# A change to a kernel

A Trainium2 kernel in raw Bass. Each change is traced through the code before it is run; then its result is given, and at the end why.

## The inputs

From the reference program:

~~~python
kernel_name = 'mk_seq_postln_d1_jaxref_r8_7ab0b0'
_drawn_inputs = setup_inputs
def setup_inputs(seed: int=0):
    np.random.seed(seed)
    _w = jnp.asarray
    def _L0_attn_setup():
        import jax, jax.numpy as jnp
        import numpy as np
        import math
        HIDDEN = 128
        HEADS = 16
        HEAD = HIDDEN // HEADS
        B, N = (2, 256)
        NEG_INF = -10000.0
        key = jax.random.key(seed)
        k1, k2, k3, k4, k5 = jax.random.split(key, 5)
        s = 1.0 / math.sqrt(HIDDEN)
        return {'encodings': jax.random.normal(k1, (B, N, HIDDEN), dtype=jnp.float32), 'attn_w': jax.random.uniform(k2, (3 * HIDDEN, HIDDEN), minval=-s, maxval=s, dtype=jnp.float32), 'attn_b': jax.random.uniform(k3, (3 * HIDDEN,), minval=-s, maxval=s, dtype=jnp.float32), 'out_w': jax.random.uniform(k4, (HIDDEN, HIDDEN), minval=-s, maxval=s, dtype=jnp.float32), 'out_b': jax.random.uniform(k5, (HIDDEN,), minval=-s, maxval=s, dtype=jnp.float32)}
    _L0_attn_in = _L0_attn_setup()
    def _L0_ffn_setup():
        import jax, jax.numpy as jnp
        import numpy as np
        INT8_MAX = 127.0
        def _absmax_scale(x, axes):
            amax = jnp.max(jnp.abs(x), axis=axes, keepdims=True)
            return jnp.maximum(amax, 1e-12) / INT8_MAX
        key = jax.random.key(seed)
        k1, k2 = jax.random.split(key)
        lhs = jax.random.normal(k1, (4, 1024, 128), dtype=jnp.float32)
        rhs = jax.random.normal(k2, (128, 128), dtype=jnp.float32)
        return {'lhs': lhs, 'rhs': rhs}
    _L0_ffn_in = _L0_ffn_setup()
    _d = {'L0_attn_encodings': _L0_attn_in['encodings'], 'L0_attn_attn_w': _L0_attn_in['attn_w'], 'L0_attn_attn_b': _L0_attn_in['attn_b'], 'L0_attn_out_w': _L0_attn_in['out_w'], 'L0_attn_out_b': _L0_attn_in['out_b'], 'L0_ffn_rhs': _L0_ffn_in['rhs']}
    _x0 = _d['L0_attn_encodings']
    _d['L0_attn_encodings'] = jax.random.normal(jax.random.fold_in(jax.random.key(seed), 1), (16, 256, 128), dtype=_x0.dtype)
    del _x0
    return _d
def setup_inputs(seed=0):
    import zlib
    import numpy as np
    out = dict(_drawn_inputs(seed))
    spreads = {}
    factors = {}
    for name, (base, spread) in spreads.items():
        noise = np.random.default_rng([zlib.crc32(name.encode()), seed]).standard_normal(out[name].shape)
        drawn = base * np.exp(spread * noise) if base else spread * noise
        out[name] = jnp.asarray(drawn.astype(out[name].dtype))
    for name, factor in factors.items():
        out[name] = (out[name] * factor).astype(out[name].dtype)
    return out
~~~

## The kernel

This version passes the check below. Parts that the changes do not touch are left out, as marked.

~~~python
import concourse.bass as bass
from concourse import mybir
from contextlib import ExitStack
F32 = mybir.dt.float32
BF16 = mybir.dt.bfloat16
ACT = mybir.ActivationFunctionType
ALU = mybir.AluOpType
AX = mybir.AxisListType
NBATCH, TOK, DIM = 16, 256, 128
HEADS, HD = 16, 8
PAIRS = HEADS // 2
# ... lines 12 to 22 stand in the diff
SCALE = float(HD) ** -0.5
MASKED = -1e30
MAGIC = 12582912.0
INT8_MAX = 127.0
EPS = 1e-5
# ... lines 28 to 34 stand in the diff
        return [(p0 + j, 0, TOK * j) for j in range(2)]
# ... lines 36 to 47 stand in the diff
    return range(-4, NBATCH + 3)
def phases(phase, before={}):
    for b in every_phase():
        if b in before:
            before[b]()
        phase(b)
# ... lines 54 to 63 left out
ACT_AT = ring_places(lambda b, u: ("exp", b, u), ACT_EXTRAS)
DVE_AT = ring_places(lambda b, u: ("max", *max_unit(b, u)), DVE_EXTRAS)
def build_program(nc, x, xt, wqkv_t, bqkv, wo_t, bo, rhs_t, out):
    ctx = ExitStack()
    with ctx:
        def sb(name, shape, dt=F32):
            return ctx.enter_context(nc.sbuf_tensor(name, shape, dt))
        def ps(name, shape, dt=F32):
            return ctx.enter_context(nc.psum_tensor(name, shape, dt))
        def sem(name):
            return ctx.enter_context(nc.semaphore(name))
# ... lines 75 to 77 left out
        bias = sb("bias", [128, 3])
# ... lines 79 to 94 left out
        warm = sb("warm", [128, 512], BF16)
# ... lines 96 to 99 left out
        qk_f = sb("qk_f", [128, 2, TOK])
        qk_rest = sb("qk_rest", [128, 2, TOK])
        qk_parts = [sb(f"qk_parts{i}", [128, PARTS, 2, TOK], BF16) for i in range(2)]
        part = [[qk_parts[i][:, n, :, :] for n in range(PARTS)] for i in range(2)]
        q_move = [sb(f"q_move{i}", [128, PAIRS, TOK], BF16) for i in range(QK_RING)]
        k_stat = [sb(f"k_stat{i}", [128, PAIRS, 2, TOK], BF16) for i in range(QK_RING)]
        v_stat = [sb(f"v_stat{i}", [128, 4, PAIRS, 32]) for i in range(RING)]
        part_max = sb("part_max", [128, 3, PAIRS, 10])
        key_max = sb("key_max", [128, 64])
        shift = sb("shift", [128, 2, 32], BF16)
# ... lines 110 to 112 left out
        heads = sb("heads", [128, TILES, DIM])
# ... lines 114 to 117 left out
        zq = sb("zq", [128, TILES, DIM])
        zq_t = sb("zq_t", [128, TOK], BF16)
        zscale = sb("zscale", [128, 3, TILES])
        ffn = sb("ffn", [128, TILES, DIM])
        r = sb("r", [128, TILES, DIM])
        o = sb("o", [128, TILES, DIM])
# ... lines 124 to 131 stand in the diff
        w_in = sem("w_in")
        bias_in = sem("bias_in")
        wo_in = sem("wo_in")
        rhs_in = sem("rhs_in")
        pool_setup = sem("pool_setup")
        dve_setup = sem("dve_setup")
        pe_setup = sem("pe_setup")
        rows_set = sem("rows_set")
        act_setup = sem("act_setup")
        bias2_in = sem("bias2_in")
        wqk_ordered = sem("wqk_ordered")
        q0_cast = sem("q0_cast")
        k0_cast = sem("k0_cast")
        first_loaded = sem("first_loaded")
# ... lines 146 to 154 stand in the diff
        act_filled = sem("act_filled")
        act_emptied = sem("act_emptied")
        dve_filled = sem("dve_filled")
        dve_emptied = sem("dve_emptied")
        per = {}
        def signal(name, n=1):
            s = sem(name)
            per[name] = n
            return name, s
        pv_done = signal("pv_done", NPV)
# ... lines 165 to 171 stand in the diff
        rstd_made = signal("rstd_made", 4)
        z_made = signal("z_made", 2)
        zscale_made = signal("zscale_made", 3)
        zq_made = signal("zq_made", 2)
        r_made = signal("r_made")
        r_stats = signal("r_stats", 4)
        rstd2_made = signal("rstd2_made", 4)
        o_made = signal("o_made", 2)
        def wait(eng, sig, b, n=None):
            if real(b):
                eng.wait_ge(sig[1], per[sig[0]] * b + (per[sig[0]] if n is None else n))
        def wait_ring(eng, sems, b, each, n=1):
            if real(b):
# ... lines 185 to 191 stand in the diff
            elif real(b):
# ... lines 193 to 201 stand in the diff
                              qk_parts[0][64 * s:64 * s + 64, k_part, 1, :]).then_inc(first_loaded, 16)
# ... lines 203 to 217 stand in the diff
            sp.dma_start(rhst[:, :], rhs_t).then_inc(rhs_in, 16)
            for b in range(2, XT_RING):
                sp.dma_start(xt_in[b][:, :], xt[b]).then_inc(xt_loaded[b], 16)
            def load_xt(b):
                if not real(b) or b < XT_RING:
                    return
                wait_place(sp, act_emptied, ACT_AT, ("v", b - XT_RING))
                sp.dma_start(xt_in[b % XT_RING][:, :], xt[b]).then_inc(xt_loaded[b % XT_RING], 16)
            def load_x(b):
                if not real(b):
                    return
                wait(sp, xb_made, b - RING)
                sp.dma_start(x_in[b % RING][:, :, :],
                             x[b].rearrange("(t p) d -> p t d", p=128)).then_inc(x_loaded[b % RING], 16)
            def write_image(b, n):
# ... lines 233 to 261 stand in the diff
                wait_place(sp, dve_emptied, DVE_AT, ("shift", b))
                wait_place(sp, act_filled, ACT_AT, ("exp", b - QK_RING, NU - 1))
                for part in range(2):
                    row = SHIFT_ROW + 2 * part
                    sp.dma_start(q_move[b % QK_RING][row:row + 2, :, :].rearrange("s p (c q) -> s (p c) q", q=32),
                                 shift[:, part, :]).then_inc(shift_loaded, 16)
            def store(b):
                if not real(b):
                    return
# ... lines 271 to 317 stand in the diff
            done = [0]
            def step(ins):
                done[0] += 1
                ins.then_inc(pool_setup, 1)
                pool.wait_ge(pool_setup, done[0])
# ... lines 323 to 331 left out
            for half in range(2):
                m = causal[64 * half:64 * half + 64, :]
                step(pool.affine_select(out=m, in_=m, compare_op=ALU.is_gt, fill=0.0,
                                        base=0, pattern=[[-1, KB]], channel_multiplier=1))
            step(pool.memset(shift_on[:, :, :], 0.0))
# ... lines 337 to 343 stand in the diff
                    return
# ... lines 345 to 355 stand in the diff
                if not real(b):
                    return
                wait_ring(pool, x_loaded, b, 1)
                wait_place(pool, dve_emptied, DVE_AT, ("out", b - 1))
                pool.tensor_tensor(xb[:, :, :], x_in[b % RING][:, :, :],
                                   bo_sum[:, :].unsqueeze(1).to_broadcast([128, TILES, DIM]),
# ... lines 362 to 374 left out
            def add_residual(b):
                if not real(b):
                    return
                wait_place(pool, dve_emptied, DVE_AT, ("ffn", b))
                wait(pool, o_made, b - 1)
                pool.tensor_tensor(r[:, :, :], ffn[:, :, :], z[b % RING][:, :, :], ALU.add).then_inc(r_made[1], 1)
# ... lines 381 to 387 left out
                    pool.tensor_scalar(o[:, t, :], r[:, t, :], rstd[1][:, 0, t:t + 1], rstd[1][:, 1, t:t + 1],
                                       ALU.mult, ALU.add).then_inc(o_made[1], 1)
# ... lines 390 to 402 stand in the diff
            def exponentials(b, u):
                if not real(b):
                    return
                at = ACT_AT["exp", b, u]
                wait(act, pv_done, b - 1, PV_OF_UNIT[u] + 1)
                act.wait_ge(act_filled, at + 1)
                act.activation(probs[u][:, :], act_bank[at % ACT_BANKS][:, :], ACT.Exp,
                               scale=SCALE).then_inc(act_emptied, 1)
            def qk_from_psum(b, w):
                if not real(b):
# ... lines 413 to 430 stand in the diff
                at = ACT_AT["v", b]
                wait(act, pv_done, b - RING)
                act.wait_ge(act_filled, at + 1)
                for s in range(2):
                    half = slice(64 * s, 64 * s + 64)
                    src = act_bank[at % ACT_BANKS][half, 0:TOK].rearrange("k (b p i) -> k b p i", b=4, i=HD)
                    last = act.activation(v_stat[b % RING][half, :, :, 16 * s:16 * s + HD], src, ACT.Copy)
                last.then_inc(act_emptied, 1)
            def pv_from_psum(b):
                if not real(b):
                    return
                wait(act, pv_done, b)
                wait_place(act, dve_filled, DVE_AT, ("pv", b - 1))
                act.activation(heads_t[:, :, :], pv_bank[:, :, :], ACT.Copy).then_inc(pv_out[1], 1)
            def heads_from_psum(b):
                if not real(b):
                    return
                at = ACT_AT["heads", b]
                wait_place(act, dve_filled, DVE_AT, ("out", b - 1))
                act.wait_ge(act_filled, at + 1)
                act.activation(heads_d[:, :], act_bank[at % ACT_BANKS][:, 0:TOK], ACT.Copy).then_inc(act_emptied, 1)
            def norm1(b):
# ... lines 453 to 455 left out
                wait_place(act, dve_emptied, DVE_AT, ("ffn", b - RING))
# ... lines 457 to 459 left out
            def round_z(b):
# ... lines 461 to 463 left out
                wait_place(act, act_filled, ACT_AT, ("zq", b - 1))
# ... lines 465 to 467 left out
            def zq_from_psum(b):
# ... lines 469 to 471 left out
                wait_place(act, dve_filled, DVE_AT, ("ffn", b - 1))
                act.wait_ge(act_filled, at + 1)
                act.activation(zq_t[:, :], act_bank[at % ACT_BANKS][:, 0:TOK], ACT.Copy,
                               bias=-MAGIC).then_inc(act_emptied, 1)
            def zeros(out, cols):
                src = warm[:, :].bitcast(F32).unsqueeze(1).to_broadcast([128, cols // 256, 256])
                return act.activation(out.rearrange("r (a c) -> r a c", c=256), src, ACT.Copy)
            def first_qk():
                at = ACT_AT["q", 0]
                act.wait_ge(act_filled, at + 1)
                q = act_bank[at % ACT_BANKS][:, 0:TOK]
                act.activation(part[0][0][:, 0, :], q, ACT.Identity, bias=bias[:, 0:1]).then_inc(q0_cast, 1)
# ... lines 484 to 505 stand in the diff
                        at = 16 * s + HD
                        act.activation(v_stat[i][half, :, :, at:at + 1],
                                       warm[half, 0:32].rearrange("r (b p i) -> r b p i", b=4, i=1), ACT.Copy, bias=1.0)
            act.dma_start(wqkv[:, :, :], wqkv_t).then_inc(w_in, 16)
            act.wait_ge(warm_zeroed, 1)
            act.activation(table_taken[:, :], warm[:, 0:1], ACT.Exp).then_inc(warmed, 1)
            act.wait_ge(w_in, 16)
            act.activation(wqk[:, 0, :].rearrange("c (x p) -> c x p", p=PAIRS),
                           wqkv[:, 0, :].rearrange("c (p x) -> c x p", p=PAIRS), ACT.Copy).then_inc(wqk_ordered, 1)
            act.wait_ge(bias_in, 16)
            first_qk()
# ... lines 517 to 538 stand in the diff
                ins.then_inc(dve_setup, 1)
                dve.wait_ge(dve_setup, n)
            dve.memset(warm[:, :].bitcast(F32), 0.0).then_inc(warm_zeroed, 1)
            dve.memset(k_stat[0][:, :, :, :].bitcast(F32), 0.0).then_inc(rows_set, 1)
            dve.memset(part_max[:, :, :, :], MASKED).then_inc(rows_set, 1)
            dve.wait_ge(rows_set, 2)
            dve.wait_ge(w_in, 16)
            dve.tensor_copy(wqk[:, 1, :].rearrange("c (x p) -> c x p", p=PAIRS),
                            wqkv[:, 1, :].rearrange("c (p x) -> c x p", p=PAIRS)).then_inc(wqk_ordered, 1)
            def rhs_scales():
                dve.wait_ge(pool_setup, 10)
                dve.wait_ge(bias2_in, 16)
                step(dve.tensor_scalar(bv_all[:, :], ones[:, :], bias_in_order[:, 2:3], None, ALU.mult), 1)
                dve.wait_ge(rhs_in, 16)
                step(dve.tensor_reduce(rcol[:, 0:1], rhst[:, :], op=ALU.max, axis=AX.X, apply_absolute_value=True), 2)
                step(dve.tensor_scalar(rcol[:, 1:2], rcol[:, 0:1], 1e-12, 1.0 / INT8_MAX, ALU.max, ALU.mult), 3)
                step(dve.reciprocal(rcol[:, 2:3], rcol[:, 1:2]), 4)
            def set_up():
# ... lines 557 to 562 stand in the diff
                step(dve.tensor_copy(rhs_scale[:, :], pv_bank[:, 0, DIM:2 * DIM]), 9)
                dve.wait_ge(pe_setup, 3)
                dve.tensor_copy(rhs_q[:, :], pv_bank[:, 1, 0:64].bitcast(BF16)).then_inc(dve_setup, 1)
            def maxima(b, u):
                if not real(b):
                    return
                kind, p0 = UNITS[u]
                at = DVE_AT["max", b, u]
                first, last = ((0, 8), (2, 10), (4, 8))[kind]
# ... lines 572 to 577 left out
            def join_maxima(b):
                if not real(b):
                    return
                wait_place(dve, dve_emptied, DVE_AT, ("max", b, NU - 1))
                wait_place(dve, dve_filled, DVE_AT, ("shift", b - 1))
# ... lines 583 to 585 left out
                wait(dve, max_joined, b, 1)
                dve.tensor_tensor(by_pair[:, :, 6:8], by_pair[:, :, 6:8], part_max[:, 1, :, 8:10],
# ... lines 588 to 594 stand in the diff
                    return
                at = DVE_AT["shift", b]
                turned = dve_bank[at % DVE_BANKS]
                if step == 0:
# ... lines 599 to 601 left out
                elif step == 1:
# ... lines 603 to 605 left out
                    dve.tensor_copy(shift[:, 0, :], turned[:, 64:96]).then_inc(shift_made[1], 1)
                else:
                    wait(dve, shift_made, b, 2)
                    dve.tensor_tensor(shift[:, 1, :], turned[:, 64:96], shift[:, 0, :],
                                      ALU.subtract).then_inc(dve_emptied, 1)
            def normalise(b, step):
                if not real(b):
                    return
                at = DVE_AT["pv", b]
                cols = dve_bank[at % DVE_BANKS][:, :].rearrange("q (h c) -> q h c", c=16)
                if step == 0:
                    dve.wait_ge(dve_filled, at + 1)
                    dve.reciprocal(rden[:, :], cols[:, :, HD]).then_inc(rden_made[1], 1)
                else:
                    wait(dve, rden_made, b)
                    wait_place(dve, act_filled, ACT_AT, ("heads", b - 1))
                    dve.tensor_tensor(heads[:, :, :].rearrange("q t (h i) -> q (t h) i", i=HD), cols[:, :, 0:HD],
                                      rden[:, :].unsqueeze(2).to_broadcast([128, 32, HD]),
                                      ALU.mult).then_inc(dve_emptied, 1)
            def first_sum(b, step):
# ... lines 626 to 643 left out
            def scales(b, step):
                if not real(b):
                    return
                if step == 0:
                    wait(dve, z_made, b)
                    wait(dve, zq_made, b - 1)
                    wait_place(dve, dve_emptied, DVE_AT, ("ffn", b - 1))
# ... lines 651 to 659 left out
            def scale_ffn(b):
# ... lines 661 to 665 left out
                for t in range(TILES):
                    last = dve.scalar_tensor_tensor(out=ffn[:, t, :], in0=dve_bank[at % DVE_BANKS][:, t * DIM:(t + 1) * DIM],
# ... lines 668 to 670 left out
            def second_stats(b, step):
# ... lines 672 to 677 left out
                else:
                    wait(dve, r_stats, b, 2)
                    wait(dve, rstd2_made, b - 1)
# ... lines 681 to 713 stand in the diff
                dve.wait_ge(act_filled, at + 1)
                k = act_bank[at % ACT_BANKS][:, 0:TOK].rearrange("c (b k) -> c b k", b=4)
                k_first = part[0][0][:, 1, :].rearrange("c (k b) -> c b k", b=4)
                k_rest = qk_rest[:, 1, :].rearrange("c (k b) -> c b k", b=4)
# ... lines 718 to 736 stand in the diff
            def act_ring(name):
                at = ACT_AT[name]
                if at >= ACT_BANKS:
                    pe.wait_ge(act_emptied, at + 1 - ACT_BANKS)
# ... lines 741 to 746 left out
            def scores(b, u, bank, rows):
                kind, p0 = UNITS[u]
# ... lines 749 to 753 left out
                return pe.matmul(columns, identb[:, :],
                                 causal[:, :].unsqueeze(1).unsqueeze(1).to_broadcast([128, 2, 1 if kind == FULL else 2, KB]),
                                 start=False, stop=True, skip_group_check=True)
            def scores_for_max(b, u):
                if not real(b):
# ... lines 759 to 764 stand in the diff
                    return
                if u == 0:
# ... lines 767 to 774 stand in the diff
                if not real(b):
                    return
                us = PV_GROUPS[n]
                if n == 0:
                    wait(pe, pv_out, b - 1)
                    wait_place(pe, act_emptied, ACT_AT, ("v", b))
                wait_place(pe, act_emptied, ACT_AT, ("exp", b, us[-1]))
# ... lines 782 to 797 left out
            def project_qk(b, w):
                if not real(b):
                    return
                if w == 0:
                    wait_ring(pe, xt_loaded, b, 1)
                bank = act_ring(("qk"[w], b))
                pe.matmul(bank[:, 0:TOK], wqk[:, w, :], xt_in[b % XT_RING][:, :],
                          start=True, stop=True).then_inc(act_filled, 1)
# ... lines 806 to 816 left out
            def turn_pv(b):
                if not real(b):
                    return
                wait(pe, pv_out, b)
                bank = dve_ring(("pv", b))
                for t in range(TILES):
                    for g in range(2):
                        c = (2 * t + g) * 128
                        last = pe.transpose(bank[:, c:c + 128], heads_t[:, g, t * 128:(t + 1) * 128], ident[:, :])
                last.then_inc(dve_filled, 1)
            def turn_heads(b):
                if not real(b):
                    return
                wait_place(pe, dve_emptied, DVE_AT, ("pv", b))
# ... lines 831 to 834 left out
            def project_out(b):
                if not real(b):
                    return
                wait_place(pe, act_emptied, ACT_AT, ("heads", b))
                bank = dve_ring(("out", b))
                for t in range(TILES):
                    last = pe.matmul(bank[:, t * DIM:(t + 1) * DIM], heads_d[:, t * 128:(t + 1) * 128], wo[:, :],
                                     start=(t == 0), stop=True, skip_group_check=True)
                last.then_inc(dve_filled, 1)
# ... lines 844 to 851 left out
            def feed_forward(b):
                if not real(b):
                    return
                wait_place(pe, act_emptied, ACT_AT, ("zq", b))
# ... lines 856 to 860 left out
            def setup():
                pe.wait_ge(wo_in, 32)
                pe.wait_ge(dve_setup, 7)
                pe.matmul(pv_bank[:, 0, 0:DIM], bv_all[:, :], wo[:, :], start=True, stop=True).then_inc(pe_setup, 1)
                pe.matmul(pv_bank[:, 0, DIM:2 * DIM], ones[:, :], rhs_diag[:, :], start=True, stop=True).then_inc(pe_setup, 1)
                pe.wait_ge(dve_setup, 9)
                pe.transpose(pv_bank[:, 1, 0:64].bitcast(BF16), rhs_tq[:, :], identb[:, :]).then_inc(pe_setup, 1)
                pe.wait_ge(dve_setup, 10)
            def warm_up(n):
                pe.wait_ge(warm_zeroed, 1)
# ... lines 871 to 873 left out
            def phase(b):
                if b < -1:
                    project_qk(b + 4, 0)
                    project_qk(b + 4, 1)
# ... lines 878 to 913 stand in the diff
    from concourse.bass_utils import run_bass_kernel_spmd
    x = np.ascontiguousarray(L0_attn_encodings)
    w = np.asarray(L0_attn_attn_w).reshape(HEADS, 3, HD, DIM)
    b = np.asarray(L0_attn_attn_b).reshape(HEADS, 3, HD)
# ... lines 918 to 932 left out
~~~

## The check

Each version is built for the chip and then run in the instruction-level simulator with its race detector on. The run must end, and the outputs must be finite and agree with the reference within bounds. A version can fail by a data race, a semaphore race, a deadlock, NaN or inf, wrong values, a read of memory that it has not written, or a refusal by the build. The simulator fills memory that was never written with NaN and refuses most reads of bytes that still belong to an earlier tile. The race detector takes semaphore waits and drains, with what follows from them, as order. Queue order serves between TensorE's matmuls and transposes, except in the row-tile case below; on another engine it does not order a compute instruction's write after an earlier compute instruction's read, whatever the distance. It also counts as data races, when nothing orders them, two engines on one PSUM bank and 32-partition quadrant, reads included; two matmuls from different row tiles of one tiling mode into one bank and quadrant; and two Pool instructions in which different Q7 cores both read or both write the same 16 partitions, the cores being counted from each operand's start partition. A wait on an engine's compute instruction covers its earlier compute instructions. Most reads of SBUF or PSUM bytes last written under another tensor's name are refused, padding included.

## Change 1, to the kernel above

~~~diff
--- before.py
+++ after.py
@@ -12,11 +12,11 @@
 TILES = TOK // 128
 KB = 64
 PARTS = 3
-PRODUCTS = ((0, 0), (0, 1), (0, 2), (1, 0), (1, 1), (2, 0))
-GROUPS = (((0, 2), (0, 0)), ((0, 0), (1, 2)), ((1, 1), (0, 1)))
-assert sorted(p for q, k in GROUPS for p in zip(q, k)) == list(PRODUCTS)
-FIRST_LOADS, READS = 3 * len(PRODUCTS), 4 * len(GROUPS)
-SHIFT_ROW = 124
+PRODUCTS = ((0, 0), (2, 0), (0, 1), (0, 2), (1, 0), (1, 1))
+NPROD, ROWS = len(PRODUCTS), 2 * HD
+FIRST_LOADS, READS, WRITES = 3 * NPROD, NPROD, 2 * PARTS
+K_PLANE = ROWS * PAIRS * 2 * TOK
+LAST_ROW, SHIFT_ROW = NPROD * ROWS, 124
 DEPTH = SHIFT_ROW + 4
 FIRST_WARM, SECOND_WARM = 4, 8
 QK_RING, XT_RING, RING = 4, 4, 3
@@ -28,7 +28,7 @@
 FULL, ENDS, THIRD = 0, 1, 2
 UNITS = [(kind, 4 * g + o) for g in range(2) for kind, o in ((FULL, 0), (FULL, 2), (ENDS, 0), (ENDS, 2), (THIRD, 0))]
 NU = len(UNITS)
-LEAD = 8
+LEAD = 6
 def pieces(u):
     kind, p0 = UNITS[u]
     if kind == FULL:
@@ -36,12 +36,12 @@
     if kind == ENDS:
         return [(p0 + j, blk, TOK * j + at) for j in range(2) for blk, at in ((1, 0), (3, 3 * KB))]
     return [(p0 + j, 2, 2 * KB * j) for j in range(4)]
-PV_GROUPS = [(0, 1), (2, 3, 4), (5, 6), (7, 8, 9)]
+PV_GROUPS = [(u, u + 1) for u in range(0, NU, 2)]
 NPV = len(PV_GROUPS)
 PV_OF_UNIT = {u: n for n, us in enumerate(PV_GROUPS) for u in us}
 ACT_BANKS, DVE_BANKS = 4, 3
-ACT_EXTRAS = {0: [("v", 1)], 1: [("zq", -3)], 6: [("q", 4), ("k", 4)], 8: [("heads", -1)]}
-DVE_EXTRAS = {0: [("out", -2)], 4: [("ffn", -3)], 5: [("shift", 1), ("pv", -1)]}
+ACT_EXTRAS = {1: [("v", 1), ("zq", -3)], 3: [("q", 4)], 5: [("k", 4)], 7: [("heads", -1)]}
+DVE_EXTRAS = {4: [("ffn", -3)], 5: [("pv", -1), ("shift", 1)], 9: [("out", -1)]}
 def real(b):
     return 0 <= b < NBATCH
 def every_phase():
@@ -124,8 +124,10 @@
         stats = [sb(f"stats{n}", [128, TILES, 6]) for n in range(2)]
         moments = [sb(f"moments{n}", [128, TILES, 2]) for n in range(2)]
         rstd = [sb(f"rstd{n}", [128, 3, TILES]) for n in range(2)]
-        image = [nc.dram_tensor(f"image{i}", (2, PARTS, 2, HD, PAIRS * TOK), BF16, kind="Internal").ap()
-                 for i in range(QK_RING)]
+        q_image = [nc.dram_tensor(f"q_image{i}", (PARTS, ROWS, PAIRS * TOK), BF16, kind="Internal").ap()
+                   for i in range(QK_RING)]
+        k_image = [nc.dram_tensor(f"k_image{i}", (PARTS * K_PLANE + 2 * TOK,), BF16, kind="Internal").ap()
+                   for i in range(QK_RING)]
         act_bank = [ps(f"act_bank{i}", [128, 512]) for i in range(ACT_BANKS)]
         dve_bank = [ps(f"dve_bank{i}", [128, 512]) for i in range(DVE_BANKS)]
         pv_bank = ps("pv_bank", [128, 2, TOK])
@@ -146,9 +148,11 @@
         warm_zeroed = sem("warm_zeroed")
         warmed = sem("warmed")
         ones_loaded = sem("ones_loaded")
+        rows_copied = [sem(f"rows_copied{i}") for i in range(QK_RING)]
         x_loaded = [sem(f"x_loaded{i}") for i in range(RING)]
         xt_loaded = [sem(f"xt_loaded{i}") for i in range(XT_RING)]
         image_written = [sem(f"image_written{i}") for i in range(QK_RING)]
+        image_zeroed = [sem(f"image_zeroed{i}") for i in range(QK_RING)]
         qk_loaded = [sem(f"qk_loaded{i}") for i in range(QK_RING)]
         shift_loaded = sem("shift_loaded")
         stored = sem("stored")
@@ -165,7 +169,7 @@
         pv_out = signal("pv_out")
         max_joined = signal("max_joined", 2)
         shift_made = signal("shift_made", 2)
-        qk_split = signal("qk_split", 3)
+        qk_split = signal("qk_split", 4)
         rden_made = signal("rden_made")
         xb_made = signal("xb_made")
         y_stats = signal("y_stats", 4)
@@ -185,7 +189,7 @@
                 eng.wait_ge(sems[b % len(sems)], 16 * (each * (b // len(sems)) + n))
         def wait_written(eng, b):
             if real(b) and b > 0:
-                eng.wait_ge(image_written[b % QK_RING], 16 * PARTS * (b // QK_RING + (b % QK_RING > 0)))
+                eng.wait_ge(image_written[b % QK_RING], 16 * WRITES * (b // QK_RING + (b % QK_RING > 0)))
         def wait_loaded(eng, b):
             if b == 0:
                 eng.wait_ge(first_loaded, 16 * FIRST_LOADS)
@@ -193,9 +197,9 @@
                 eng.wait_ge(qk_loaded[b % QK_RING], 16 * READS * (b // QK_RING + (b % QK_RING > 0)))
         def place_first(eng, product, heads):
             q_part, k_part = PRODUCTS[product]
-            row = 2 * HD * product
+            row = ROWS * product
             if heads is None:
-                eng.dma_start(q_move[0][row:row + 2 * HD, :, :], qk_parts[0][:, q_part, 0, :]).then_inc(first_loaded, 16)
+                eng.dma_start(q_move[0][row:row + ROWS, :, :], qk_parts[0][:, q_part, 0, :]).then_inc(first_loaded, 16)
                 return
             for s in heads:
                 eng.dma_start(k_stat[0][row + HD * s:row + HD * s + HD, :, s, :],
@@ -203,15 +207,19 @@
         def wait_place(eng, semaphore, at, name):
             if real(name[1]):
                 eng.wait_ge(semaphore, at[name] + 1)
-        POOL_FIRST = 14
-        ACT_ROWS = 1 + 2 * (QK_RING - 2)
+        POOL_FIRST = 13
         DVE_SETUP = 10
         block = ctx.enter_context(nc.Block())
         @block.sync
         def _(sp):
+            def zero_image(i):
+                whole = k_image[i][0:PARTS * K_PLANE].rearrange("(r a q) -> r a q", r=128, q=512)
+                sp.dma_start(whole, warm[:, :].unsqueeze(1).to_broadcast([128, PARTS * K_PLANE // (128 * 512), 512])).then_inc(image_zeroed[i], 16)
             sp.dma_start(xt_in[0][:, :], xt[0]).then_inc(xt_loaded[0], 16)
             sp.dma_start(bias[:, :], bqkv.rearrange("(p x) w -> x p w", p=PAIRS)).then_inc(bias_in, 16)
             sp.dma_start(xt_in[1][:, :], xt[1]).then_inc(xt_loaded[1], 16)
+            sp.wait_ge(warm_zeroed, 1)
+            zero_image(1)
             sp.dma_start(wo[:, :], wo_t).then_inc(wo_in, 16)
             sp.dma_start(bo_all[:, :], bo.rearrange("(a n) -> a n", a=1).to_broadcast([128, DIM])).then_inc(wo_in, 16)
             sp.dma_start(bias_in_order[:, :], bqkv).then_inc(bias2_in, 16)
@@ -233,29 +241,34 @@
                 if not real(b) or b == 0:
                     return
                 if n == 0:
-                    wait_place(sp, act_emptied, ACT_AT, ("k", b))
+                    wait(sp, qk_split, b, 1)
                     wait_loaded(sp, b - QK_RING)
+                    if b <= QK_RING:
+                        sp.wait_ge(image_zeroed[b % QK_RING], 16)
                 else:
-                    wait(sp, qk_split, b, 1 + n)
-                sp.dma_start(image[b % QK_RING][:, n].rearrange("w s i (p q) -> (s i p) w q", p=PAIRS),
-                             qk_parts[b % 2][:, n, :, :]).then_inc(image_written[b % QK_RING], 16)
-            def two_of(parts, a, b):
+                    wait(sp, qk_split, b, 2 + n)
+                k = k_image[b % QK_RING][n * K_PLANE:(n + 1) * K_PLANE + 2 * TOK].rearrange("(s e) -> s e", s=2)
+                k = k[:, 0:K_PLANE // 2].rearrange("s (x q) -> s x q", q=2 * TOK)[:, :, 0:TOK]
+                sp.dma_start(q_image[b % QK_RING][n].rearrange("x (p q) -> (x p) q", p=PAIRS),
+                             qk_parts[b % 2][:, n, 0, :]).then_inc(image_written[b % QK_RING], 16)
+                sp.dma_start(k, qk_parts[b % 2][:, n, 1, :]).then_inc(image_written[b % QK_RING], 16)
+            def two_of(planes, parts):
+                a, b = parts
                 if a == b:
-                    return parts[a].unsqueeze(0).to_broadcast([2, HD, PAIRS * TOK])
-                return parts[a:b + 1:b - a]
+                    return planes[a].unsqueeze(0).to_broadcast([2, ROWS, planes.shape[-1]])
+                return planes[a:b + 1:b - a]
             def read_image(b):
                 if not real(b) or b == 0:
                     return
                 wait_written(sp, b)
                 wait_place(sp, act_filled, ACT_AT, ("exp", b - QK_RING, NU - 1))
                 slot = b % QK_RING
-                for g, (q_parts, k_parts) in enumerate(GROUPS):
-                    for s in range(2):
-                        rows = slice(32 * g + 16 * s, 32 * g + 16 * s + 16)
-                        sp.dma_start(q_move[slot][rows, :, :],
-                                     two_of(image[slot][0, :, s], *q_parts)).then_inc(qk_loaded[slot], 16)
-                        sp.dma_start(k_stat[slot][rows, :, s, :],
-                                     two_of(image[slot][1, :, s], *k_parts)).then_inc(qk_loaded[slot], 16)
+                k = k_image[slot][0:PARTS * K_PLANE].rearrange("(n x q) -> n x q", n=PARTS, x=ROWS)
+                for product in range(0, NPROD, 2):
+                    rows = slice(ROWS * product, ROWS * (product + 2))
+                    q_two, k_two = zip(*PRODUCTS[product:product + 2])
+                    sp.dma_start(q_move[slot][rows, :, :], two_of(q_image[slot], q_two)).then_inc(qk_loaded[slot], 16)
+                    sp.dma_start(k_stat[slot][rows, :, :, :], two_of(k, k_two)).then_inc(qk_loaded[slot], 16)
             def load_shift(b):
                 if not real(b):
                     return
@@ -271,47 +284,49 @@
                 wait(sp, o_made, b)
                 sp.dma_start(out[b].rearrange("(t p) d -> p t d", p=128), o[:, :, :]).then_inc(stored, 16)
             def set_shift_rows():
+                sp.wait_ge(pool_setup, POOL_FIRST)
+                sp.wait_ge(rows_set, 1)
                 sp.dma_start(k_stat[0][SHIFT_ROW:DEPTH, :, :, :],
                              shift_on[SHIFT_ROW:DEPTH, :, :].unsqueeze(1).to_broadcast([4, PAIRS, 2, TOK])).then_inc(ones_loaded, 16)
-            def copy_shift_rows():
-                sp.wait_ge(act_setup, ACT_ROWS)
-                sp.wait_ge(ones_loaded, 16)
-                for i in range(1, QK_RING):
-                    sp.dma_start(k_stat[i][SHIFT_ROW:DEPTH, :, :, :],
-                                 k_stat[0][SHIFT_ROW:DEPTH, :, :, :]).then_inc(ones_loaded, 16)
+            def copy_rows(i):
+                if i == 1:
+                    sp.wait_ge(ones_loaded, 16)
+                sp.dma_start(q_move[i][LAST_ROW:SHIFT_ROW, :, :], q_move[0][LAST_ROW:SHIFT_ROW, :, :]).then_inc(rows_copied[i], 16)
+                sp.dma_start(k_stat[i][LAST_ROW:DEPTH, :, :, :], k_stat[0][LAST_ROW:DEPTH, :, :, :]).then_inc(rows_copied[i], 16)
             def place_first_queries():
                 sp.wait_ge(pool_setup, 1)
                 sp.wait_ge(q0_cast, 1)
-                for product in (0, 1, 2):
-                    place_first(sp, product, None)
-                wait(sp, qk_split, 0, 2)
-                for product in (3, 4):
+                for product in (0, 2, 3):
                     place_first(sp, product, None)
                 wait(sp, qk_split, 0, 3)
-                place_first(sp, 5, None)
+                for product in (4, 5):
+                    place_first(sp, product, None)
+                wait(sp, qk_split, 0, 4)
+                place_first(sp, 1, None)
                 sp.wait_ge(rows_set, 1)
-                place_first(sp, 2, range(2))
-            def next_rows_stand():
-                sp.wait_ge(pool_setup, POOL_FIRST)
-                sp.wait_ge(act_setup, 1)
+                place_first(sp, 3, range(2))
             def phase(b):
-                write_image(b + 3, 1)
+                if b == -3:
+                    place_first_queries()
+                    set_shift_rows()
+                    zero_image(2)
+                    zero_image(3)
+                if b == -1:
+                    load_shift(0)
                 write_image(b + 3, 2)
-                if b < 0:
-                    load_shift(b + 1)
+                load_xt(b + 5)
                 read_image(b + 3)
-                if b == -3:
-                    sp.wait_ge(pool_setup, POOL_FIRST)
-                    set_shift_rows()
-                load_xt(b + 5)
+                if b in (-2, -1, 0):
+                    copy_rows(b + 3)
                 if b >= 0:
                     load_shift(b + 1)
                 load_x(b)
                 write_image(b + 4, 0)
+                write_image(b + 4, 1)
+                if b == -1:
+                    zero_image(0)
                 store(b - 3)
-                if b == -1:
-                    copy_shift_rows()
-            phases(phase, {-3: place_first_queries, -2: next_rows_stand})
+            phases(phase)
             sp.wait_ge(stored, 16 * NBATCH)
         @block.gpsimd
         def _(pool):
@@ -337,7 +352,6 @@
             for row in (SHIFT_ROW, SHIFT_ROW + 2):
                 step(pool.affine_select(out=shift_on[:, :, :], in_=shift_on[:, :, :], compare_op=ALU.not_equal, fill=1.0,
                                         base=-row, pattern=[[-1, 2], [0, TOK]], channel_multiplier=1))
-            step(pool.memset(k_stat[1][:, :, :, :].bitcast(F32), 0.0))
             assert done[0] == POOL_FIRST, done[0]
             def split(b, last):
                 if not real(b) or b == 0:
@@ -345,11 +359,16 @@
                 first, second, third = part[b % 2]
                 if not last:
                     wait_place(pool, act_emptied, ACT_AT, ("k", b))
+                    wait_written(pool, b - 2)
+                    if b == 2:
+                        wait_loaded(pool, 0)
+                    pool.tensor_copy(first, qk_f[:, :, :]).then_inc(qk_split[1], 1)
+                    wait(pool, qk_split, b, 1)
                     wait(pool, qk_split, b - 1)
                     pool.tensor_tensor(qk_rest[:, :, :], qk_f[:, :, :], first,
                                        ALU.subtract).then_inc(qk_split[1], 1)
                 else:
-                    wait(pool, qk_split, b, 2)
+                    wait(pool, qk_split, b, 3)
                     pool.tensor_tensor(third, qk_rest[:, :, :], second,
                                        ALU.subtract).then_inc(qk_split[1], 1)
             def add_bias(b):
@@ -390,13 +409,13 @@
             def sum_stands():
                 pool.wait_ge(dve_setup, DVE_SETUP)
             def phase(b):
+                split(b + 3, True)
                 norm_factors(b - 2, 0, y_stats, rstd_made)
                 add_bias(b - 1)
                 add_residual(b - 3)
                 split(b + 4, False)
                 norm_factors(b - 3, 1, r_stats, rstd2_made)
                 norm2(b - 3)
-                split(b + 4, True)
             phases(phase, {1: sum_stands})
         @block.scalar
         def _(act):
@@ -413,18 +432,12 @@
                     return
                 at = ACT_AT["qk"[w], b]
                 if w == 0:
-                    wait(act, qk_split, b - 1, 1)
-                    wait_written(act, b - 2)
-                    if b == 2:
-                        wait_loaded(act, 0)
+                    wait(act, qk_split, b - 1, 2)
                 act.wait_ge(act_filled, at + 1)
-                src = act_bank[at % ACT_BANKS][:, 0:TOK]
-                first, whole = part[b % 2][0][:, w, :], qk_f[:, w, :]
+                src, dst = act_bank[at % ACT_BANKS][:, 0:TOK], qk_f[:, w, :]
                 if w == 1:
-                    src = src.rearrange("c (b k) -> c b k", b=4)
-                    first, whole = (d.rearrange("c (k b) -> c b k", b=4) for d in (first, whole))
-                act.activation(first, src, ACT.Identity, bias=bias[:, w:w + 1])
-                act.activation(whole, src, ACT.Identity, bias=bias[:, w:w + 1]).then_inc(act_emptied, 1)
+                    src, dst = src.rearrange("c (b k) -> c b k", b=4), dst.rearrange("c (k b) -> c b k", b=4)
+                act.activation(dst, src, ACT.Identity, bias=bias[:, w:w + 1]).then_inc(act_emptied, 1)
             def v_from_psum(b):
                 if not real(b):
                     return
@@ -484,22 +497,18 @@
                 act.activation(qk_f[:, 0, :], q, ACT.Identity, bias=bias[:, 0:1]).then_inc(act_emptied, 1)
                 act.wait_ge(rows_set, 1)
                 act.wait_ge(k0_cast, 1)
-                for product in (0, 3, 5):
+                for product in (0, 1, 4):
                     place_first(act, product, range(2))
-                wait(act, qk_split, 0, 2)
-                for product in (1, 4):
+                wait(act, qk_split, 0, 3)
+                for product in (2, 5):
                     place_first(act, product, range(2))
-                cols = q_move[1][:, :, :].rearrange("r p q -> r (p q)").bitcast(F32)
-                zeros(cols[:, 0:512], 512).then_inc(act_emptied, 1)
-                zeros(cols[:, 512:1024], 512).then_inc(act_setup, 1)
+                wait(act, qk_split, 0, 1)
+                zeros(v_stat[0][:, :, :, :].rearrange("r b p i -> r (b p i)"), 1024).then_inc(act_emptied, 1)
             def later_rows():
-                for i in range(2, QK_RING):
-                    zeros(q_move[i][:, :, :].rearrange("r p q -> r (p q)").bitcast(F32), 1024).then_inc(act_setup, 1)
-                    zeros(k_stat[i][:, :, :, :].rearrange("r p s q -> r (p s q)").bitcast(F32), 2048).then_inc(act_setup, 1)
-                for i in range(RING):
+                for i in range(1, RING):
                     last = zeros(v_stat[i][:, :, :, :].rearrange("r b p i -> r (b p i)"), 1024)
                 last.then_inc(act_setup, 1)
-                act.wait_ge(act_setup, ACT_ROWS + 1)
+                act.wait_ge(act_setup, 1)
                 for i in range(RING):
                     for s in range(2):
                         half = slice(64 * s, 64 * s + 64)
@@ -517,22 +526,21 @@
             def phase(b):
                 for u in range(NU):
                     exponentials(b, u)
-                    if u == 0:
+                    if u == 1:
+                        pv_from_psum(b - 1)
                         v_from_psum(b + 1)
-                    if u == 1:
                         zq_from_psum(b - 3)
-                    if u == 3:
-                        pv_from_psum(b - 1)
+                    if u == 3 and b > -4:
+                        qk_from_psum(b + 4, 0)
                     if u == 4:
                         norm1(b - 2)
-                    if u == 6 and b > -4:
-                        qk_from_psum(b + 4, 0)
+                    if u == 5 and b > -4:
                         qk_from_psum(b + 4, 1)
+                    if u == 7:
+                        heads_from_psum(b - 1)
                     if u == 8:
-                        heads_from_psum(b - 1)
-                    if u == 9:
                         round_z(b - 2)
-            phases(phase, {-2: later_rows})
+            phases(phase, {-1: later_rows})
         @block.vector
         def _(dve):
             def step(ins, n):
@@ -557,6 +565,7 @@
                 step(dve.tensor_scalar(rhs_int[:, :], rhst[:, :], rcol[:, 2:3], MAGIC, ALU.mult, ALU.add), 5)
                 step(dve.tensor_scalar(rhs_tq[:, :], rhs_int[:, :], MAGIC, None, ALU.subtract), 6)
                 step(dve.tensor_scalar(rhs_diag[:, :], ident[:, :], rcol[:, 1:2], None, ALU.mult), 7)
+            def set_up_sums():
                 dve.wait_ge(pe_setup, 2)
                 dve.wait_ge(wo_in, 32)
                 step(dve.tensor_tensor(bo_sum[:, :], pv_bank[:, 0, 0:DIM], bo_all[:, :], ALU.add), 8)
@@ -588,7 +597,7 @@
                                   ALU.max).then_inc(max_joined[1], 1)
             def second_part(b):
                 if real(b):
-                    wait(dve, qk_split, b, 1)
+                    wait(dve, qk_split, b, 2)
                     dve.tensor_copy(part[b % 2][1], qk_rest[:, :, :]).then_inc(qk_split[1], 1)
             def make_shift(b, step):
                 if not real(b):
@@ -681,33 +690,39 @@
                     for t in range(TILES):
                         dve.bn_aggr(moments[1][:, t, :], stats[1][:, t, :]).then_inc(r_stats[1], 1)
             def phase(b):
-                if b in (-3, -2):
-                    second_part(b + 4)
+                if b == -3:
+                    second_part(1)
                 for u in range(NU):
                     maxima(*max_unit(b, u))
-                    if u == 0:
-                        first_sum(b - 2, 0)
-                        first_sum(b - 2, 1)
                     if u == 1:
                         first_sum(b - 2, 2)
+                    if u == 3:
                         join_maxima(b + 1)
                     if u == 4:
                         scale_ffn(b - 3)
                     if u == 5:
+                        normalise(b - 1, 0)
                         make_shift(b + 1, 0)
-                        normalise(b - 1, 0)
+                        normalise(b - 1, 1)
                         make_shift(b + 1, 1)
                         make_shift(b + 1, 2)
-                        normalise(b - 1, 1)
+                        if b == -1:
+                            rhs_scales()
+                            set_up()
                     if u == 6:
+                        scales(b - 2, 0)
                         second_stats(b - 3, 0)
-                        scales(b - 2, 0)
+                    if u == 7:
+                        scales(b - 2, 1)
                         second_stats(b - 3, 1)
-                        scales(b - 2, 1)
-                    if u == 7:
                         scales(b - 2, 2)
-                    if u == 8 and b > -2:
+                    if u == 8 and b > -3:
                         second_part(b + 4)
+                    if u == 9:
+                        first_sum(b - 1, 0)
+                        first_sum(b - 1, 1)
+                        if b == -1:
+                            set_up_sums()
             def first_split():
                 at = ACT_AT["k", 0]
                 dve.wait_ge(bias_in, 16)
@@ -718,19 +733,15 @@
                 dve.tensor_scalar(k_first, k, bias[:, 1:2], None, ALU.add).then_inc(k0_cast, 1)
                 dve.wait_ge(k0_cast, 1)
                 dve.scalar_tensor_tensor(out=k_rest, in0=k, scalar=bias[:, 1:2], in1=k_first, op0=ALU.add,
-                                         op1=ALU.subtract).then_inc(k0_cast, 1)
-                dve.wait_ge(q0_cast, 1)
+                                         op1=ALU.subtract).then_inc(qk_split[1], 1)
                 wait_place(dve, act_emptied, ACT_AT, ("q", 0))
                 dve.tensor_tensor(qk_rest[:, 0, :], qk_f[:, 0, :], part[0][0][:, 0, :],
                                   ALU.subtract).then_inc(qk_split[1], 1)
-                dve.wait_ge(k0_cast, 2)
                 second_part(0)
-                wait(dve, qk_split, 0, 2)
+                wait(dve, qk_split, 0, 3)
                 dve.tensor_tensor(part[0][2], qk_rest[:, :, :], part[0][1],
                                   ALU.subtract).then_inc(qk_split[1], 1)
             first_split()
-            rhs_scales()
-            set_up()
             phases(phase)
         @block.tensor
         def _(pe):
@@ -759,6 +770,8 @@
                     return
                 if u == 0:
                     wait_loaded(pe, b)
+                    if 0 < b < QK_RING:
+                        pe.wait_ge(rows_copied[b], 32)
                 scores(b, u, dve_ring(("max", b, u)), SHIFT_ROW).then_inc(dve_filled, 1)
             def scores_for_exp(b, u):
                 if not real(b):
@@ -767,8 +780,6 @@
                     if b == 0:
                         warm_up(SECOND_WARM)
                         pe.wait_ge(ones_loaded, 16)
-                    if b == 1:
-                        pe.wait_ge(ones_loaded, 16 * QK_RING)
                     pe.wait_ge(shift_loaded, 32 * (b + 1))
                 scores(b, u, act_ring(("exp", b, u)), DEPTH).then_inc(act_filled, 1)
             def pv(b, n):
@@ -878,36 +889,38 @@
                 for u in range(NU):
                     scores_for_max(*max_unit(b, u))
                     scores_for_exp(b, u)
-                    if u == 0:
-                        project_out(b - 2)
+                    if u == 1:
+                        pv(b - 1, 4)
                         project_v(b + 1)
-                    if u == 1:
                         turn_zq(b - 3)
-                    if u == 2:
-                        pv(b - 1, 3)
+                    if u == 3:
+                        if b >= -1:
+                            project_qk(b + 4, 0)
+                        pv(b, 0)
                     if u == 4:
-                        pv(b, 0)
                         feed_forward(b - 3)
                     if u == 5:
+                        turn_pv(b - 1)
                         turn_maxima(b + 1)
-                        turn_pv(b - 1)
+                        if b >= -1:
+                            project_qk(b + 4, 1)
+                        pv(b, 1)
                         if b == NBATCH:
                             warm_up(4)
-                    if u == 6 and b >= -1:
-                        project_qk(b + 4, 0)
-                        project_qk(b + 4, 1)
                     if u == 7:
-                        pv(b, 1)
-                    if u == 8:
                         turn_heads(b - 1)
+                        pv(b, 2)
                         if b == NBATCH:
                             warm_up(2)
                     if u == 9:
-                        pv(b, 2)
+                        if b == -1:
+                            setup()
+                        project_out(b - 1)
+                        pv(b, 3)
             warm_up(FIRST_WARM)
             pe.wait_ge(w_in, 16)
             pe.wait_ge(wqk_ordered, 2)
-            phases(phase, {-2: setup})
+            phases(phase)
 def kernel(L0_attn_encodings, L0_attn_attn_w, L0_attn_attn_b, L0_attn_out_w, L0_attn_out_b, L0_ffn_rhs):
     import numpy as np
     import concourse.bacc as bacc
~~~

### Trace

1. Inventory, in diff order.
- PRODUCTS is reordered; NPROD=6, ROWS=16, READS=6, WRITES=6, K_PLANE=65536, LAST_ROW=96. LEAD goes 8→6. PV_GROUPS becomes five pairs. ACT_EXTRAS and DVE_EXTRAS are re-placed.
- DRAM `image` splits into `q_image` and padded `k_image`. New semaphores are `rows_copied` and `image_zeroed`. `qk_split` goes from 3 to 4 increments per batch.
- SP: `zero_image`, new `write_image`/`read_image`, `copy_rows`, reordered phases.
- Pool: the k_stat[1] memset goes (POOL_FIRST 13); `split` gains a copy to `first`; the third part moves to the next phase.
- ACT: one activation per q/k; fewer zero fills; `later_rows` at -1.
- DVE: `second_part` waits for 2; setup moves into phase -1; `first_split` increments qk_split earlier.
- PE: waits on rows_copied; `setup` in phase -1; extras moved.

2. Does the k image address correctly? The plane view has 65536+512=66048 elements, so `s=1` starts at 33024 = 8 rows of 4096 plus 256, which is the second TOK half of row 8. Inside, x=i*8+p steps 512. The source partition is s*64+i*8+p, in agreement with the `c (x p)` order. The last element ends at 33024+63*512+256=65536, inside the plane. For n=2 the view ends at 197120, the tensor's size. The padding is never written or read.

3. Are the zero halves written first? `zero_image` covers 128*3*512=196608 elements from `warm`, after `warm_zeroed`. Slots 1, 2, 3 and 0 are zeroed at the start, at -3, -3 and -1. `write_image(b,0)` for b=1..4 waits `image_zeroed[b%4] >= 16`, and batch 4 is written in phase 0. That wait orders the writes after the zeros.

4. Read-back: the pairs give q (0,2), (0,0), (1,1) and k (0,0), (1,2), (0,1); the strides 2 and 1 are positive. Six DMAs add 96 to `qk_loaded`, which is 16*READS; six writes add 96 to `image_written`. The counts agree.

5. Rows 96..123 of slots 1..3: who writes them? `copy_rows(i)` copies q rows 96:124 and k rows 96:128 from slot 0. SP has passed `pool_setup` 13, `rows_set` 1 and, at i=1, `ones_loaded` 16. PE waits `rows_copied[b] >= 32`. First placements touch rows 0:96 and load_shift touches q rows 124:128, so neither overlaps the copied source.

6. Ring orders. ACT ring: PE issues v, zq after u1, q after u3, k after u5, heads after u7, and ACT consumes the same way. DVE ring: ffn at u4, pv then shift at u5, out at u9; DVE empties pv in `normalise(b-1,1)` before `make_shift(b+1,2)`. For b<-1, PE issues q and k at the phase start, with no other real ACT-ring user between them. The body of `ring_places` is left out; the visible names agree.

7. Could phase -1 deadlock? PE `setup` at u9 needs dve_setup 7, made at DVE u5. DVE u8 `second_part(3)` needs qk_split(3,2), from Pool after k(3), which PE projected at u5. DVE `set_up_sums` then meets PE. SP `load_shift(0)` needs DVE u5, whose batch 1 maxima need batch 1 loaded in SP phase -2. No cycle appears.

8. v_stat: slot 0 is zeroed in `first_qk`, slots 1 and 2 in `later_rows`. The wait `act_setup >= 1` is on a later ACT instruction, so it covers slot 0's fill before the ones are written.

9. qk_split for batch 0, in DVE order: k_rest makes 1, q rest makes 2, `second_part(0)` makes 3, and part[0][2] makes 4. SP waits `wait(sp, qk_split, 0, 4)`, value 4, then `place_first(sp, 1, None)`, which reads q part 2, that is `qk_parts[0][:, 2, 0, :]`.

10. Which increment can be the first of batch 1? Pool phase -3 runs `split(1, False)`: `wait_place(pool, act_emptied, ACT_AT, ("k", 1))`; `wait_written(pool, -1)` emits nothing; b is not 2; then `pool.tensor_copy(first, ...).then_inc(qk_split[1], 1)`. Only afterwards come the waits for 4*1+1=5 and for `wait(pool, qk_split, b - 1)`, value 4. Is the copy ordered after DVE's fourth increment by another path?

11. That path would run through act_emptied k(1). ACT's last qk_split requirement in `first_qk` is `wait(act, qk_split, 0, 3)`, value 3; the following `wait(act, qk_split, 0, 1)` is weaker. Then `qk_from_psum(1, 0)` has `wait(act, qk_split, b - 1, 2)`, value 2, and act_filled. PE's q(1) and k(1) take ring places 2 and 3, below ACT_BANKS, so no emptied wait arises, and they depend on xt, w_in and wqk_ordered. DVE makes its fourth increment only after value 3 as well. From value 3 the two branches, DVE's third part and ACT→Pool's copy, have no edge between them.

12. Consequence: value 4 can be reached by Pool's copy increment while DVE's part[0][2] is unfinished. SP's wait for 4 then passes and the DMA could read an unfinished part. The old code placed `wait(pool, qk_split, b - 1)` before Pool's first increment of a batch; the new copy increments ahead of it. The likely timing favours DVE, since ACT has a fill and the copies of two projections to do first, yet no semaphore imposes it.

13. Does this repeat later? For b≥2, `split(b-1, True)` stands earlier on Pool in the same phase and waits for value 4(b-1)+3, so its increment precedes the copy's on one engine. DVE's third increment of b-1 is complete by then. Only the batch 0 to 1 handover is open.

14. Remaining data accesses: `qk_f` for batch 2 is rewritten after qk_split(1,2), which covers Pool's copy and subtraction. part[0][0] for batch 2 waits first_loaded through `wait_loaded(pool, 0)`; qk_rest for batch 1 is written after value 4. The f32→BF16 Pool copy is SBUF to SBUF, outside PSUM. The inner `pv` lines are left out, so the pair (4,5) crossing two head groups cannot be checked there.

15. Weighing: addresses, counts, rings and zero fills close. The structural fault is the Pool increment of qk_split that is unordered with DVE's fourth and can meet SP's wait for 4. It stands on every schedule as a missing edge and is met early, in phase -3. The forecast is a semaphore race report.

Verdict before the run: it fails with a semaphore race (chance of passing: 7 in 100).

### Result

The version failed with a semaphore race.

~~~text
SemaphoreRace: Pool (I-540) increments semaphore 150:qk_split from 4 to 5 and is not ordered after SP (I-72)'s wait for it >= 4, which can be met by DVE (I-1996) (incremented it to 4) and also by this update: on hardware the wait may pass after either.
~~~

## Trying a fix

Steps 10 to 12 found it. Pool I-540 is batch 1's `tensor_copy`, raising `qk_split` 4 to 5; DVE I-1996 writes `part[0][2]`; SP I-72 waits for 4. Pool must wait for 4 before its increment; the existing wait need only move up.

~~~diff
--- before.py
+++ after.py
@@ -363,7 +363,7 @@
                     if b == 2:
                         wait_loaded(pool, 0)
+                    wait(pool, qk_split, b - 1)
                     pool.tensor_copy(first, qk_f[:, :, :]).then_inc(qk_split[1], 1)
                     wait(pool, qk_split, b, 1)
-                    wait(pool, qk_split, b - 1)
                     pool.tensor_tensor(qk_rest[:, :, :], qk_f[:, :, :], first,
                                        ALU.subtract).then_inc(qk_split[1], 1)
~~~

Pool's copy now follows all four batch 0 increments, so it cannot help meet SP's wait for 4. No count changes. DVE makes the fourth increment in `first_split` without needing Pool's copy, and later batches' fourth increments precede on Pool itself, so no cycle arises. The remaining risk is a second fault behind the first, in the left-out `pv` or ring lines, or in the moved setup. A pass is more likely than not. Chance of passing: 77 in 100.

The patched version failed with a data race.

~~~text
RaceCondition: Single-core race (core 0)
READ(causal) without proper synchronization with prior op WRITE(causal) which is Pool instruction #8, but this READ is only synchronized with Pool instructions through #5.
Prior Instruction I-511 :  PL Memset wait:S[pool_setup]>=3 out=[dt.bfloat16@causal_set:[[64, 128], [1, 64]]] mode=Const constant=61770  update:S[pool_setup]++1
Current Instruction I-3153 :  PE Matmult out=[dt.float32@dve_bank0_set:[[512, 128], [256, 2], [1, 64]]] in=[dt.bfloat16@causal_set:[[64, 128], [0, 2], [1, 64]], dt.bfloat16@identb_set:[[128, 128], [1, 128]]] start_tensor_calc=False stop_tensor_calc=True tile_size=(128, 128) tile_position=(0, 0)  update:S[dve_filled]++1
~~~

### A second try, on top of the first

The first fault is gone; this is another that it hid. Pool I-511 is `causal`'s memset. PE I-3153, writing `dve_bank0`, is the causal matmul of `scores_for_max`, ordered only through Pool instruction 5. Before the change, `setup` ran before phase -2 on PE; its wait for `dve_setup` 7 carried DVE's wait for `pool_setup` 10. The change moved `setup` to u 9 of phase -1, after batch 0's scores. `first_loaded` does not carry the causal steps. Counted back from `POOL_FIRST` 13, the last three steps make `shift_on`, so the two `affine_select` steps finishing `causal` are 9 and 10. PE must wait for 10 before batch 0's first scores. There the wait also precedes every `dve_filled` on which DVE's maxima depend, while `setup` can stay moved.

~~~diff
--- before.py
+++ after.py
@@ -770,4 +770,6 @@
                     return
                 if u == 0:
+                    if b == 0:
+                        pe.wait_ge(pool_setup, 10)
                     wait_loaded(pe, b)
                     if 0 < b < QK_RING:
~~~

The wait orders every causal write, and the earlier Pool setup steps, before PE's first scores. Pool reaches 10 without needing PE, so no deadlock follows, and its later steps each wait for the preceding count, so they do not race with this wait. DVE's first joins inherit the order through `dve_filled`. Another dependency that the moved `setup` used to carry may still be open in a left-out line, which is the main risk. Chance of passing: 77 in 100.

The patched version passed the check.

The pass bears out both waits together on this check; the patched version was not run on a chip. Both cure. Moving `wait(pool, qk_split, b - 1)` gives up an overlap of batch 1's copy with batch 0's third part; `pe.wait_ge(pool_setup, 10)` also holds back batch 0's unmasked products, which do not read `causal`. Before PE's `phases(phase)` it would give the same order, but hold back the first projections too. "after batch 0's scores" is true of those for the maxima only: `scores_for_exp` runs in phase 0.

## Why change 1 failed

An increment that a wait did not count is safe when it is ordered after that wait, or after the increments that the wait counted; ordered after neither, it may meet the wait in their place. Before the change, `wait(pool, qk_split, b - 1)` stood ahead of Pool's first increment of a batch and gave that order. The overview page of the Trainium skill says that engines synchronize only through semaphores, so a chip could send an unfinished `part[0][2]` into `q_move[0]`. Timing probably favours DVE; not run.

The second fault follows the same page: a read on one engine needs a chain of waits back to the write on another. A block moved later takes along the waits that the lines it was moved past had inherited from it, so each of those lines that relied on them needs the order from elsewhere.

The trace in hindsight. Steps 10 to 12 decided the first fault and hold; step 13 rightly confines the overlap to batches 0 and 1. The orders in step 6 rest partly on the left-out body of `ring_places`, and step 14 leaves the inner `pv` lines unchecked. The trace tested the moved `setup` only for deadlock, in step 7, and did not ask what order PE lost with it. Step 15 therefore names one fault where the runs showed two. The second showed only once the first was mended.

To carry over. When a change adds an increment at the start of a batch on a semaphore whose count runs on from batch to batch, check for each wait on the previous batch's values that it is ordered after that wait, or after the increments which that wait counts, above all where another engine makes the first batch's increments. When a change moves a block of setup later, also list the waits in it and the reads that relied on them.
